# Placement of the cluster-assignments load in the sync engine's queue, relative to the expert page buffers and the delta loads

A Trainium2 kernel in raw Bass, reviewed for correctness before it was run.

## The reference

~~~python
import numpy as np
import jax
import jax.numpy as jnp
def _softmax(x, axis=-1):
    return jax.nn.softmax(x, axis=axis)
def _gelu(x):
    return jax.nn.gelu(x, approximate=True)
def _silu(x):
    return jax.nn.silu(x)
def _sigmoid(x):
    return jax.nn.sigmoid(x)
def _layernorm(x, axis=-1, eps=1e-05):
    m = jnp.mean(x, axis=axis, keepdims=True)
    v = jnp.var(x, axis=axis, keepdims=True)
    return (x - m) / jnp.sqrt(v + eps)
def _scatter_add(tgt, idx, src, axis=0):
    return tgt.at[idx].add(src)
def _segment_sum(src, seg, n):
    return jax.ops.segment_sum(src, seg, n)
kernel_name = 'mk_adaln_ffn_d2_seqx_r8_a4c9dd'
def setup_inputs(seed: int=0):
    np.random.seed(seed)
    _w = jnp.asarray
    def _rec_inputs():
        import jax
        import jax.numpy as jnp
        _rk = jax.random.key(seed)
        x = -0.0003929 + 0.9999 * jax.random.normal(jax.random.fold_in(_rk, 1), (128, 32, 512), jnp.float32)
        _lenS = 32 - jax.random.randint(jax.random.fold_in(_rk, 7), (128,), 0, max(1, 32 // 4) + 1, jnp.int32)
        _lenS2 = 32 - jax.random.randint(jax.random.fold_in(_rk, 8), (128,), 0, max(1, 32 // 4) + 1, jnp.int32)
        itok_B_78_3631 = jax.random.randint(jax.random.fold_in(_rk, 11), (128,), 78, 454, jnp.int32)
        itok_B_3_7 = jax.random.randint(jax.random.fold_in(_rk, 12), (128,), 3, 8, jnp.int32)
        return (x, itok_B_78_3631, itok_B_3_7)
    x, itok_B_78_3631, itok_B_3_7 = _rec_inputs()
    def _L0_cond_setup():
        import math
        import jax, jax.numpy as jnp
        import numpy as np
        B, H, N, L = (16, 32, 64, 512)
        DT_MIN, DT_MAX = (0.001, 0.1)
        def _get_kernel(log_dt, C, log_A_real, A_imag, length):
            dt = jnp.exp(log_dt)
            Cc = C[..., 0] + 1j * C[..., 1]
            A = -jnp.exp(log_A_real) + 1j * A_imag
            dtA = A * dt[:, None]
            Ct = Cc * (jnp.exp(dtA) - 1.0) / A
            P = dtA[:, :, None] * jnp.arange(length, dtype=jnp.float32)
            K = 2.0 * jnp.einsum('hn,hnl->hl', Ct, jnp.exp(P)).real
            return K
        key = jax.random.key(seed)
        ks = jax.random.split(key, 5)
        u = jax.random.normal(ks[0], (B, H, L), dtype=jnp.float32)
        log_dt = jax.random.uniform(ks[1], (H,), dtype=jnp.float32) * (math.log(DT_MAX) - math.log(DT_MIN)) + math.log(DT_MIN)
        C = jax.random.normal(ks[2], (H, N, 2), dtype=jnp.float32)
        log_A_real = jnp.log(0.5 * jnp.ones((H, N), dtype=jnp.float32))
        A_imag = math.pi * jnp.broadcast_to(jnp.arange(N, dtype=jnp.float32), (H, N))
        D = jax.random.normal(ks[3], (H,), dtype=jnp.float32)
        length = jax.random.randint(ks[4], (B,), 1, L + 1, dtype=jnp.int32)
        return {'u': u, 'log_dt': log_dt, 'C': C, 'log_A_real': log_A_real, 'A_imag': A_imag, 'D': D, 'length': length}
    _L0_cond_all = _L0_cond_setup()
    _L0_cond_in = {k: v for k, v in _L0_cond_all.items() if k in ('log_dt', 'C', 'log_A_real', 'A_imag', 'D')}
    del _L0_cond_all
    def _L0_ffn_setup():
        import jax, jax.numpy as jnp
        import numpy as np
        TOP_K = 2
        SCALING = 32.0 / 64.0
        key = jax.random.key(seed)
        ks = jax.random.split(key, 6)
        Bsz, S, Din, Dout, R, E = (4, 256, 512, 512, 64, 16)
        x = jax.random.normal(ks[0], (Bsz, S, Din), dtype=jnp.float32)
        base_w = jax.random.normal(ks[1], (Dout, Din), dtype=jnp.float32) * 0.02
        base_b = jax.random.normal(ks[2], (Dout,), dtype=jnp.float32) * 0.02
        A = jax.random.normal(ks[3], (R, Din), dtype=jnp.float32) * (1.0 / np.sqrt(Din))
        B = jax.random.normal(ks[4], (E, Dout, R), dtype=jnp.float32) * 0.02
        router_w = jax.random.normal(ks[5], (E, Din), dtype=jnp.float32) * 0.02
        return {'x': x, 'base_w': base_w, 'base_b': base_b, 'A': A, 'B': B, 'router_w': router_w}
    _L0_ffn_all = _L0_ffn_setup()
    _L0_ffn_in = {k: v for k, v in _L0_ffn_all.items() if k in ('base_w', 'base_b', 'A', 'B', 'router_w')}
    del _L0_ffn_all
    def _L1_cond_setup():
        import jax, jax.numpy as jnp
        import numpy as np
        MAX_LORAS, OUT, IN = (8, 512, 512)
        B, S = (4, 256)
        key = jax.random.key(seed)
        k1, k2, k3 = jax.random.split(key, 3)
        x = jax.random.normal(k1, (B, S, IN), dtype=jnp.float32)
        weight = jax.random.normal(k2, (MAX_LORAS, OUT, IN), dtype=jnp.float32) * 0.02
        adapter_ids = jax.random.randint(k3, (B,), 0, MAX_LORAS, dtype=jnp.int32)
        return {'x': x, 'weight': weight, 'adapter_ids': adapter_ids}
    _L1_cond_all = _L1_cond_setup()
    _L1_cond_in = {k: v for k, v in _L1_cond_all.items() if k in ('weight',)}
    del _L1_cond_all
    def _L1_ffn_setup():
        import jax, jax.numpy as jnp
        import numpy as np
        IN_F = 512
        OUT_F = 512
        N_CLUSTERS = 64
        THRESHOLD = 0.01
        TEMPERATURE = 0.1
        BATCH, SEQ = (4, 256)
        key = jax.random.key(seed)
        k1, k2, k3, k4, k5 = jax.random.split(key, 5)
        s = 1.0 / np.sqrt(IN_F)
        return {'input': jax.random.normal(k1, (BATCH, SEQ, IN_F), dtype=jnp.float32), 'weight': jax.random.normal(k2, (OUT_F, IN_F), dtype=jnp.float32) * s, 'bias': jax.random.uniform(k3, (OUT_F,), dtype=jnp.float32, minval=-s, maxval=s), 'centroids': jax.random.normal(k4, (N_CLUSTERS, IN_F), dtype=jnp.float32) * s, 'assignments': jax.random.randint(k5, (OUT_F,), 0, N_CLUSTERS, dtype=jnp.int32)}
    _L1_ffn_all = _L1_ffn_setup()
    _L1_ffn_in = {k: v for k, v in _L1_ffn_all.items() if k in ('weight', 'bias', 'centroids', 'assignments')}
    del _L1_ffn_all
    return {'x': x, 'itok_B_78_3631': itok_B_78_3631, 'itok_B_3_7': itok_B_3_7, 'L0_cond_log_dt': _L0_cond_in['log_dt'], 'L0_cond_C': _L0_cond_in['C'], 'L0_cond_log_A_real': _L0_cond_in['log_A_real'], 'L0_cond_A_imag': _L0_cond_in['A_imag'], 'L0_cond_D': _L0_cond_in['D'], 'L0_ffn_base_w': _L0_ffn_in['base_w'], 'L0_ffn_base_b': _L0_ffn_in['base_b'], 'L0_ffn_A': _L0_ffn_in['A'], 'L0_ffn_B': _L0_ffn_in['B'], 'L0_ffn_router_w': _L0_ffn_in['router_w'], 'L1_cond_weight': _L1_cond_in['weight'], 'L1_ffn_weight': _L1_ffn_in['weight'], 'L1_ffn_bias': _L1_ffn_in['bias'], 'L1_ffn_centroids': _L1_ffn_in['centroids'], 'L1_ffn_assignments': _L1_ffn_in['assignments']}
def reference(x, itok_B_78_3631, itok_B_3_7, L0_cond_log_dt, L0_cond_C, L0_cond_log_A_real, L0_cond_A_imag, L0_cond_D, L0_ffn_base_w, L0_ffn_base_b, L0_ffn_A, L0_ffn_B, L0_ffn_router_w, L1_cond_weight, L1_ffn_weight, L1_ffn_bias, L1_ffn_centroids, L1_ffn_assignments):
    import jax
    import jax.numpy as jnp
    def _L0_cond_ref(u, log_dt, C, log_A_real, A_imag, D, length):
        import math
        import jax, jax.numpy as jnp
        import numpy as np
        B, H, N, L = (16, 32, 64, 512)
        DT_MIN, DT_MAX = (0.001, 0.1)
        def _get_kernel(log_dt, C, log_A_real, A_imag, length):
            dt = jnp.exp(log_dt)
            Cc = C[..., 0] + 1j * C[..., 1]
            A = -jnp.exp(log_A_real) + 1j * A_imag
            dtA = A * dt[:, None]
            Ct = Cc * (jnp.exp(dtA) - 1.0) / A
            P = dtA[:, :, None] * jnp.arange(length, dtype=jnp.float32)
            K = 2.0 * jnp.einsum('hn,hnl->hl', Ct, jnp.exp(P)).real
            return K
        Bq, Hq, Lq = u.shape
        K = _get_kernel(log_dt, C, log_A_real, A_imag, Lq)
        n = 2 * Lq
        kf = jnp.fft.rfft(K, n=n)
        uf = jnp.fft.rfft(u, n=n)
        y = jnp.fft.irfft(uf * kf[None], n=n)[..., :Lq]
        y = y + u * D[:, None]
        mask = (jnp.arange(Lq)[None, :] < length[:, None]).astype(u.dtype)
        return y * mask[:, None, :]
    def _L0_ffn_ref(x, base_w, base_b, A, B, router_w):
        import jax, jax.numpy as jnp
        import numpy as np
        TOP_K = 2
        SCALING = 32.0 / 64.0
        base_out = jnp.einsum('bsi,oi->bso', x, base_w) + base_b
        res_hidden = jnp.einsum('bsi,ri->bsr', x, A)
        logits = jnp.einsum('bsi,ei->bse', x, router_w)
        probs = jax.nn.softmax(logits, axis=-1)
        topw, topi = jax.lax.top_k(probs, TOP_K)
        topw = topw / (jnp.sum(topw, axis=-1, keepdims=True) + 1e-06)
        num_experts = B.shape[0]
        combine = jnp.sum(jax.nn.one_hot(topi, num_experts, dtype=x.dtype) * topw[..., None], axis=-2)
        delta = jnp.einsum('bse,bsr,eor->bso', combine, res_hidden, B)
        return base_out + delta * SCALING
    def _L1_cond_ref(x, weight, adapter_ids):
        import jax, jax.numpy as jnp
        import numpy as np
        MAX_LORAS, OUT, IN = (8, 512, 512)
        B, S = (4, 256)
        w = weight[adapter_ids]
        return jnp.einsum('bsi,boi->bso', x, w)
    def _L1_ffn_ref(input, weight, bias, centroids, assignments):
        import jax, jax.numpy as jnp
        import numpy as np
        IN_F = 512
        OUT_F = 512
        N_CLUSTERS = 64
        THRESHOLD = 0.01
        TEMPERATURE = 0.1
        BATCH, SEQ = (4, 256)
        shape = input.shape
        x = input.reshape(-1, shape[-1])
        dots = jax.nn.softmax(x @ centroids.T / TEMPERATURE, axis=-1)
        hits = dots > THRESHOLD
        query_sel = jnp.any(hits, axis=1)
        cluster_sel = jnp.any(hits, axis=0)
        row_sel = cluster_sel[assignments]
        dense = x @ weight.T + bias
        out = jnp.where(query_sel[:, None] & row_sel[None, :], dense, jnp.zeros((), dense.dtype))
        return out.reshape(*shape[:-1], -1)
    x = x + _L0_ffn_ref(_L0_cond_ref(x, L0_cond_log_dt, L0_cond_C, L0_cond_log_A_real, L0_cond_A_imag, L0_cond_D, itok_B_78_3631), L0_ffn_base_w, L0_ffn_base_b, L0_ffn_A, L0_ffn_B, L0_ffn_router_w)
    x = x + _L1_ffn_ref(_L1_cond_ref(x, L1_cond_weight, itok_B_3_7), L1_ffn_weight, L1_ffn_bias, L1_ffn_centroids, L1_ffn_assignments)
    return x
_drawn_inputs = setup_inputs
def setup_inputs(seed=0):
    import zlib
    import numpy as np
    out = dict(_drawn_inputs(seed))
    spreads = {'L0_cond_log_A_real': (-0.6931471824645996, 0.594)}
    factors = {'L0_ffn_base_b': 3.262, 'L1_ffn_bias': 2.863}
    for name, (base, spread) in spreads.items():
        noise = np.random.default_rng([zlib.crc32(name.encode()), seed]).standard_normal(out[name].shape)
        drawn = base * np.exp(spread * noise) if base else spread * noise
        out[name] = jnp.asarray(drawn.astype(out[name].dtype))
    for name, factor in factors.items():
        out[name] = (out[name] * factor).astype(out[name].dtype)
    return out
~~~

## The kernel before

This version failed with a data race:

~~~text
RaceCondition: Single-core race (core 0)
WRITE(centroids_then_assignments) without proper synchronization with prior op READ(centroids_then_assignments) which is PE instruction #1919, but this WRITE is only synchronized with PE instructions through #1902. The current op is SDMA packets on HWDGE queue of SP (qSPDynamicHW) engines 0,1,2,3,4,5,6,7,8,9,10,11,12,13,14,15 (#168 on engine 0).
Prior Instruction I-9094 :  PE Matmult wait:S[gatedT_lo]>=16 out=[dt.float32@work1_set:[[512, 64], [1, 128]]] in=[dt.float32@ident_set:[[128, 128], [1, 128]], dt.float32@centroids_then_assignments_set:[[512, 128], [1, 64]]] start_tensor_calc=True stop_tensor_calc=True is_transpose=True tile_size=(128, 64) tile_position=(0, 0) 
Current Instruction I-1119 :  SP DMACopy wait:S[merged_c_in_psum]>=8 out=[dt.int32@centroids_then_assignments_set:[[512, 64], [1, 512]]] in=[dt.int32@in_L1_ffn_assignments_dram_set:[[0, 64], [1, 512]]] queue=qSPDynamicHW mode=Copy oob_is_err=True cce_op=AluOpType.bypass single_packet=False ant_dge_precooked=False  update:S[assignments_loaded]+=16
~~~

Parts that the change does not touch are left out, as marked.

~~~python
import math
from contextlib import ExitStack
import concourse.bass as bass
from concourse import mybir
P = 128
B, H, L = 128, 32, 512
LB = L // P
NM = 64
E, R = 16, 64
AR = R + E
IDS = 8
C = 64
GH = 4
NG = H // GH
XB = 3
TB = 4
NT = B // TB + IDS - 1
TD = 6
TK = 3
NTD = 40
NS = -(-NT // TD)
PAIRS = NT // 3
XR = 4
DR = 2
RB = 6
FA, FB = 16, 32
KPITCH = L + P
SCALING = 0.5
MAGIC = 1.5 * 2.0 ** 23
TURN = 6.283185
DOTS = 6
NWT = LB + 1
PREP = [("expert", e) for e in range(E)] + [("ffn", k) for k in range(LB)] + [("centroids", 0)]
HW = L // 2 + AR // 2
REC = R + 1
PLACES = B * H + P
NQ = 2
LISTS = E
SB = 4
SLOTS = 80
NBATCH = SLOTS // SB
DL = 6
PTS = 6
NMERGE = LB * IDS
ORDER = (4, 5, 6, 7, 0, 1, 2, 3)
MERGE_BATCH = [1, 2, 4, 5, 7, 8, 10, 11, 13, 14, 16, 17]
NM2 = len(MERGE_BATCH)
MERGE_TILE = [-1] * 3 + [3 * p for p in range(PAIRS) for _ in range(1 + (p in (3, 8)))] + [NT] * 2
MERGE_TURN = [None] * NM2 + MERGE_TILE
assert len(MERGE_TURN) == NMERGE
IDLE = 8
UNUSED = (96, 2000)
FILLS = [(1, 0), (8, 1), (8, 9)]
FILL = 17
SPARES = FILL * P
D_ROWS = NQ * B * H + SPARES + IDLE * P
REC_ROWS = LISTS * PLACES + IDLE * P
F32 = mybir.dt.float32
F32R = mybir.dt.float32r
I32 = mybir.dt.int32
BF16 = mybir.dt.bfloat16
U32 = mybir.dt.uint32
ALU = mybir.AluOpType
ACT = mybir.ActivationFunctionType
AX = mybir.AxisListType.X
def build(nc, x, lengths, adapter_ids, log_dt, ssm_c, log_a_real, a_imag, ssm_d, base_w, base_b,
          lora_a, lora_b, router_w, cond_w, ffn_w, ffn_bias, centroids, assignments, out):
    ctx = ExitStack()
    def sem(name):
        return ctx.enter_context(nc.semaphore(name))
    def alloc(stack, name, shape, dt=F32):
        return stack.enter_context(nc.sbuf_tensor(name, shape, dt))
    k_dram = nc.dram_tensor("k_rev", (2, H, KPITCH), F32, kind="Internal").ap()
    x1_dram = nc.dram_tensor("x1_base_sorted", (B * H, L), F32, kind="Internal").ap()
    d_dram = nc.dram_tensor("expert_deltas_sorted", (D_ROWS, L), F32, kind="Internal").ap()
    x1_tile = nc.dram_tensor("x1_by_tile", (NT, P, L), F32, kind="Internal").ap()
    rec_dram = nc.dram_tensor("gated_by_expert", (REC_ROWS, REC), F32, kind="Internal").ap()
    with ctx:
        ident = alloc(ctx, "ident", [P, P])
        tile_id = alloc(ctx, "tile_adapter", [1, NTD], I32)
        tile_src = alloc(ctx, "tile_of_part", [1, NTD], I32)
        sort_row = alloc(ctx, "sorted_row", [P, NG], U32)
        slot_off = alloc(ctx, "slot_threshold_added", [P, NTD])
# ... lines 84 to 119 left out
        ones_b = alloc(l0, "ones_b", [P, P], BF16)
        row_id = alloc(l0, "delta_row_of_head", [P, H, NQ], I32)
        s_n = alloc(l0, "slot_counts", [P, E])
        s_ni = alloc(l0, "slot_counts_i", [P, E], I32)
        s_pages = alloc(l0, "slot_pages", [P, E])
        s_tri = alloc(l0, "experts_ahead", [P, E, E])
# ... lines 126 to 135 left out
        s_e = alloc(l0, "slot_expert_numbers", [P, E])
        page_row = alloc(l0, "page_of_slot", [1, P], I32)
        exp_row = alloc(l0, "expert_of_slot", [1, P], I32)
        f_sel = alloc(l0, "list_of_fill", [P, LISTS])
        f_pr = alloc(l0, "fill_products", [P, LISTS])
        f_at = alloc(l0, "fill_start", [P, 1])
        f_i = alloc(l0, "fill_start_i", [P, 2], I32)
        f_s = alloc(l0, "fill_start_f", [P, 2])
        f_end = alloc(l0, "fill_end", [P, 1])
# ... lines 145 to 189 left out
        k_zero = carve(P, H)
        len_i = carve(B).bitcast(I32)
        len_f = carve(B)
        pos = carve(LB)
        spaces, off = [sorting[:, :]], [0]
        quad = carve(TB * P).rearrange("p (q r h) -> p q r h", q=TB, r=TB)
        ids_ri = carve(B).bitcast(I32)
        ids_ci = carve(1).bitcast(I32)
        ids_r = carve(B)
        ids_c = carve(2)
# ... lines 200 to 209 left out
        hi_tile = carve(IDS)
        shift_i = carve(IDS).bitcast(I32)
        n_parts = carve(IDS)
        first_part = carve(IDS)
        oh_at = carve(IDS)
        place = carve(8)
        place_i = carve(1).bitcast(I32)
        first_of = carve(2)
        g_iota = carve(NG)
# ... lines 219 to 256 left out
        cidx = alloc(fold, "cluster_index", [C, 1])
        onehot = wide[0:C, :]
        fold.close()
        rows = [w_id[:, n, :] for n in range(LB)] + [rows2[:, n, :] for n in range(2)]
# ... lines 261 to 277 left out
        def bank(name):
            return ctx.enter_context(nc.psum_tensor(name, [P, 512], F32))
        accp = [ctx.enter_context(nc.psum_tensor(f"acc{j}", [P, 2, 512], F32)) for j in range(GH // 2)]
# ... lines 281 to 367 left out
        s_l1l = sem("ffn_bias_loaded")
        s_asg = sem("assignments_loaded")
        s_l1c = sem("layer1_consts")
        s_xr = [sem(f"base_rows_loaded_{n}") for n in range(XR)]
# ... lines 372 to 381 left out
        dt_sh = sem("dots_shifted_ready")
        dt_exp = sem("dots_exp_ready")
        cnt_ps = sem("hit_counts_in_psum")
        cs_rdy = sem("cluster_sel_ready")
        rs_ps = sem("row_sel_in_psum")
        s_rl = [sem(f"rows_loaded_{n}") for n in range(RB)]
        xe_ps = sem("x1T_in_psum")
        xe_hi = sem("x1T_hi")
        xe_lo = sem("x1T_lo")
        ft_ps = sem("dense_in_psum")
        ft_ev = sem("dense_evacuated")
        ft_sel = sem("dense_selected")
        o_rdy = sem("out_tile_ready")
        row_rdy = sem("out_rows_of_tile_ready")
        s_out = [sem(f"out_stored_{n}") for n in range(RB)]
        block = ctx.enter_context(nc.Block())
        def weight_out(k, part):
            if k < LB:
                return wa[part][:, k, :, 0:L // 2]
            return wa[part][:, :, :, L // 2:HW]
        def weight_in_psum(k, cols):
            src = acc[k % GH][:, 0:cols]
            if k < LB:
                return src.rearrange("p (h c) -> p h c", h=2)
            return src.rearrange("p (k h c) -> p k h c", k=LB, h=2)
        def prep_lows(t):
            return sum(kind != "centroids" for kind, n in PREP[:t])
        def stores_of(n, ring):
            return 16 * len(range(n, NT, ring))
        def merged(m):
            return ORDER[m // LB], m % LB
        def merge_bank(m):
            return bb[m % 2][:, :] if m < NM2 else acc[m % LB]
        def merges_at(t):
            return [m for m in range(NM2, NMERGE) if MERGE_TURN[m] == t]
        class Chain:
            def __init__(self, eng, s, base=0):
                self.eng, self.s, self.base, self.n = eng, s, base, 0
                self.others = {}
            def after(self, ins, other=None):
                if other is not None:
                    self.others[other.name] = self.others.get(other.name, 0) + 1
                    ins.then_inc(other, 1)
                    self.eng.wait_ge(other, self.others[other.name])
                    return
                self.n += 1
                ins.then_inc(self.s, 1)
                self.eng.wait_ge(self.s, self.base + self.n)
        def load_x(sp, n, i, g):
            sp.dma_start(xg[n][:, i, :], x[:, bass.ds(GH * g + i, 1), :].rearrange("b h l -> b (h l)")
                         ).then_inc(s_x[n], 16)
        hankel = bass.AP(k_dram.tensor, 0, [[1, P], [H * KPITCH, 2], [KPITCH, H], [1, L]])
        def load_hankel(sp, g, i):
            src = hankel[:, :, bass.ds(GH * g + i, 1), :].rearrange("p s h l -> p s (h l)")
            sp.dma_start(sk[i][:, :, :].bitcast(F32), src).then_inc(s_sk[i], 16)
        rec_pages = rec_dram.rearrange("(t p) c -> t p c", p=P)
        def load_page(eng, s):
            page = eng.value_load(page_row[0:1, s:s + 1], min_val=0, max_val=REC_ROWS // P - 1)
            eng.dma_start(pt[s // SB % PTS][:, s % SB, :], rec_pages[bass.ds(page, 1), :, :]
                          .rearrange("t p c -> (t p) c")).then_inc(s_pt[s // SB % PTS], 16)
        @block.sync
        def _(sp):
            def twice(t):
                return bass.AP(t.tensor, 0, [[NM, H], [0, 2], [1, NM]])
            sp.dma_start(modes[:, 0, :], twice(log_a_real)).then_inc(s_par, 16)
            sp.dma_start(modes[:, 1, :], twice(a_imag)).then_inc(s_par, 16)
            sp.dma_start(c_raw, ssm_c).then_inc(s_par, 16)
            sp.dma_start(dt_bc, bass.AP(log_dt.tensor, 0, [[0, P], [1, H]])).then_inc(s_par, 16)
            sp.dma_start(len_i, bass.AP(lengths.tensor, 0, [[0, P], [1, B]])).then_inc(s_len, 16)
            sp.dma_start(ids_ri, bass.AP(adapter_ids.tensor, 0, [[0, P], [1, B]])).then_inc(s_ids, 16)
            sp.dma_start(ids_ci, adapter_ids.rearrange("(b a) -> b a", a=1)).then_inc(s_ids, 16)
            sp.dma_start(w_id[:, :, :], base_w.rearrange("(a p) l -> p a l", p=P)).then_inc(s_w0l, 16)
            sp.dma_start(ar_raw[0:R, :], lora_a).then_inc(s_arl, 16)
            sp.dma_start(ar_raw[R:AR, :], router_w).then_inc(s_arl, 16)
            for i in range(GH):
                load_x(sp, 0, i, 0)
            sp.wait_ge(s_cst, 1)
            sp.dma_start(d_add[FA - 1:FA, :], ssm_d.rearrange("(a h) -> a h", a=1)).then_inc(s_db, 16)
            sp.dma_start(b0_bc[:, :], bass.AP(base_b.tensor, 0, [[0, P], [1, L]])).then_inc(s_db, 16)
            for a in range(4):
                sp.dma_start(b_raw[:, a, :, :], lora_b[:, P * a:P * a + P, :].rearrange("e p r -> p e r")
                             ).then_inc(s_bl, 16)
            cw = cond_w.rearrange("e (a p) k -> e p a k", p=P)
            sp.wait_ge(s_rev, 4)
            sp.dma_start(w_id[:, :, :], ffn_w.rearrange("(a p) o -> p a o", p=P)).then_inc(s_fwl, 16)
            sp.dma_start(cent_raw, centroids).then_inc(s_fwl, 16)
            sp.wait_ge(s_klo, 1)
            for n in range(2):
                dst = bass.AP(k_dram.tensor, n * H * KPITCH, [[FB, FA], [KPITCH, H], [1, FB]])
                sp.dma_start(dst, k_split[n].bitcast(F32)).then_inc(s_kst, 16)
                dst0 = bass.AP(k_dram.tensor, n * H * KPITCH + L, [[KPITCH, H], [1, P]])
                sp.dma_start(dst0, k_zero).then_inc(s_kst, 16)
            sp.wait_ge(s_kst, 64)
            for i in range(GH):
                load_hankel(sp, 0, i)
            for g in (1, 2):
                for i in range(GH):
                    load_x(sp, g, i, g)
            for g in range(1, NG):
                if g >= NG - 3:
                    if g == NG - 3:
                        sp.wait_ge(t_rdy, 5)
                        sp.wait_ge(pr_ps, E)
                    sp.dma_start(raw[g - NG + 4][:, :, :], cw[g - NG + 4, :, :, :]).then_inc(s_raw[g - NG + 4], 16)
                for i in range(GH):
                    sp.wait_ge(y_ps, GH * g + i - GH + 1)
                    load_hankel(sp, g, i)
                    if i == 1 and XB <= g + 1 < NG:
                        sp.wait_ge(x1_st[(g + 1) % XB], 16 * ((g + 1) // XB))
                        for i2 in range(GH):
                            load_x(sp, (g + 1) % XB, i2, g + 1)
            sp.wait_ge(s_wps, NWT)
            sp.wait_ge(pr_ps, len(PREP))
            sp.dma_start(raw[0][:, :, :], cw[0, :, :, :]).then_inc(s_raw[0], 16)
            for e in range(4, IDS):
                sp.wait_ge(mc_ps, e - 3)
                sp.dma_start(raw[e % 4][:, :, :], cw[e, :, :, :]).then_inc(s_raw[e % 4], 16)
            def load_block(m):
                e, k = merged(m)
                if m >= 2:
                    sp.wait_ge(cw_lo, m - 1)
                sp.dma_start(w_blk[m % 2], cw[e, :, :, P * k:P * k + P].rearrange("a p k -> p a k")
                             ).then_inc(s_raw[m % 2], 16)
            sp.wait_ge(mc_ps, 6)
            for m in range(2):
                load_block(m)
            sp.wait_ge(tb_rdy, 2)
            sp.wait_ge(s_fill, 16 + 16 * len(FILLS))
            for n in range(2):
                sp.wait_ge(s_rec[n], 16 * GH * NQ * NG // 2)
            for b in range(NBATCH):
                if b >= PTS:
                    for s in range(SB * (b - PTS), SB * (b - PTS) + SB):
                        sp.wait_ge(s_add[s % DL], 16 * (s // DL + 1))
                for j in range(SB - 1):
                    load_page(sp, SB * b + j)
                for m in range(2, NM2 + 2):
                    if (PTS - 1 if m < 4 else MERGE_BATCH[m - 4] + 5) == b:
                        load_block(m)
            sp.wait_ge(mc_ps, IDS)
            sp.dma_start(onehot.bitcast(I32), bass.AP(assignments.tensor, 0, [[0, C], [1, L]])).then_inc(s_asg, 16)
            x1_parts = x1_dram.rearrange("(t p) l -> t p l", p=P)
            d_parts = d_dram[0:NQ * B * H, :].rearrange("(q t p) l -> t p q l", q=NQ, p=P)
            def load_base(t):
                part = sp.value_load(tile_src[0:1, t:t + 1], min_val=0, max_val=B // TB - 1)
                sp.dma_start(xr[t % XR], x1_parts[bass.ds(part, 1), :, :].rearrange("t p l -> (t p) l")
                             ).then_inc(s_xr[t % XR], 16)
                return part
            def load_deltas(t, part):
                sp.dma_start(dr[t % DR], d_parts[bass.ds(part, 1), :, :, :].rearrange("t p q l -> (t p) q l")
                             ).then_inc(s_dr[t % DR], 16)
            for n in range(XB):
                sp.wait_ge(x1_st[n], 16 * len(range(n, NG, XB)))
            parts = [load_base(t) for t in range(XR - 1)]
            for n in range(DL):
                sp.wait_ge(s_add[n], 16 * len(range(n, SLOTS, DL)))
            for t in range(DR):
                load_deltas(t, parts[t])
            for t in range(NT):
                sp.wait_ge(x1_sum, t + 1)
                sp.dma_start(x1_tile[t, :, :], xr[t % XR]).then_inc(s_xst[t % XR], 16)
                if t + DR < NT:
                    load_deltas(t + DR, parts[t + DR])
                if t + XR - 1 < NT:
                    if t:
                        sp.wait_ge(s_xst[(t - 1) % XR], 16 * ((t - 1) // XR + 1))
                        sp.wait_ge(xd_ps, t)
                    parts.append(load_base(t + XR - 1))
                for m in range(NM2 + 2, NMERGE):
                    if max(MERGE_TURN[m - 2] - 5, 0) == t:
                        load_block(m)
            def load_rows(t, n):
                sp.dma_start(rows[n], x1_tile[bass.ds(t, 1), :, :].rearrange("t p l -> (t p) l")).then_inc(s_rl[n], 16)
            for n in range(XR):
                sp.wait_ge(s_xst[n], stores_of(n, XR))
            sp.wait_ge(cw_lo, LB * IDS)
            for n in range(RB):
                load_rows(n, n)
            sp.wait_ge(m_ps, LB * IDS)
            sp.dma_start(b1_bc[:, :], bass.AP(ffn_bias.tensor, 0, [[0, P], [1, L]])).then_inc(s_l1l, 16)
            with sp.Fori(1, NT // RB) as c:
                for n in range(RB):
                    sp.wait_ge(o_rdy, RB * c + n + 1)
                    load_rows(RB * c + n, n)
            for t in range(NT // RB * RB, NT):
                sp.wait_ge(o_rdy, t + 1)
                load_rows(t, t % RB)
            for n in range(RB):
                sp.wait_ge(s_out[n], 16 * len(range(n, NT, RB)))
        S = {name: small[:, k, :] for k, name in enumerate(
            "dt ear th nal tu tr t0 ea tnh sn sh em1 t1 t2 t3 er1 ei den rden gr gi cr ci k1 k2 u32 r32 t32".split())}
        def bc(t, n):
            return t.rearrange("p (h o) -> p h o", o=1).broadcast_to([P, H, n])
        def row(t, n):
            return t.rearrange("p (o b) -> p o b", o=1).broadcast_to([P, H, n])
        @block.gpsimd
        def _(pool):
            g = nc.gpsimd
            pool.sem_inc(o_rdy, RB)
            chain = Chain(pool, s_pool)
            imprecise = dict(allow_small_or_imprecise_dtypes=True)
            chain.after(g.memset(ident[:, :], 0.0))
            chain.after(g.affine_select(out=ident[:, :], in_=ident[:, :], compare_op=ALU.not_equal, fill=1.0, base=0,
                            pattern=[[-1, P]], channel_multiplier=1), s_id)
            chain.after(g.memset(d_add, 0.0))
            chain.after(g.memset(phase_off[0:NM, :], 0.25), s_cst)
            chain.after(g.memset(phase_off[NM:P, :], 0.0), s_cst)
            chain.after(g.iota(bval, [[-1, FB]], base=FB - 1, channel_multiplier=0, **imprecise), s_cst)
            chain.after(g.iota(aval, [[-1, FA]], base=FA - 1, channel_multiplier=0, **imprecise), s_cst)
            chain.after(g.iota(pos, [[P, LB]], base=P - 1, channel_multiplier=-1, **imprecise), s_cst)
            chain.after(g.memset(k_zero, 0.0))
            chain.after(g.iota(iota_e[:, :], [[-1, E]], base=E, channel_multiplier=0, **imprecise), s_cst)
            def slot_constants():
                chain.after(g.memset(rpos[:, :, :, :], 1.0))
                tri32 = rpos[:, :, :, :].rearrange("p i q e -> p (i q e)")
                chain.after(g.tensor_copy(ones_b[:, :], tri32))
                chain.after(g.affine_select(out=tri32, in_=tri32, compare_op=ALU.is_ge, fill=0.0, base=-1,
                                            pattern=[[1, P]], channel_multiplier=-1))
                chain.after(g.tensor_copy(tri[:, :], tri32))
                chain.after(g.memset(rcomb[:, GH, :], 0.0))
                chain.after(g.iota(level0[:, :], [[PLACES, E]], base=0, channel_multiplier=0, **imprecise))
                chain.after(g.tensor_copy(level[:, :], level0[:, :]), rt_rdy)
                chain.after(g.memset(s_tri[:, :, :], 1.0))
                chain.after(g.affine_select(out=s_tri[:, :, :], in_=s_tri[:, :, :], compare_op=ALU.is_ge, fill=0.0,
                                            base=-1, pattern=[[1, E], [-1, E]], channel_multiplier=0), rt_rdy)
                chain.after(g.iota(s_e[:, :], [[1, E]], base=0, channel_multiplier=0, **imprecise), rt_rdy)
                chain.after(g.iota(s_num[:, :], [[0, 1]], base=0, channel_multiplier=1, **imprecise), rt_rdy)
                chain.after(g.iota(s_page0[:, :], [[PLACES // P, E]], base=0, channel_multiplier=0, **imprecise), rt_rdy)
                chain.after(g.memset(f_sel[:, :], 1.0))
                chain.after(g.affine_select(out=f_sel[:, :], in_=f_sel[:, :], compare_op=ALU.is_ge, fill=0.0, base=0,
                                            pattern=[[-(P // LISTS), LISTS]], channel_multiplier=1))
                chain.after(g.affine_select(out=f_sel[:, :], in_=f_sel[:, :], compare_op=ALU.is_ge, fill=0.0,
                                            base=P // LISTS - 1, pattern=[[P // LISTS, LISTS]], channel_multiplier=-1),
                            rt_rdy)
                chain.after(g.iota(f_pr[:, :], [[-(P // LISTS), LISTS]], base=0, channel_multiplier=1, **imprecise),
                            rt_rdy)
                chain.after(g.memset(pad[:, :, :], 0.0))
                pad_row = pad[:, :, R].bitcast(I32)
                chain.after(g.iota(idle[:, :, R].bitcast(I32), [[P, IDLE]], base=NQ * B * H + SPARES, channel_multiplier=1))
                g.dma_start(rec_dram[LISTS * PLACES:REC_ROWS, :].rearrange("(t p) c -> p t c", p=P), idle
                            ).then_inc(s_fill, 16)
                pool.wait_ge(s_fill, 16)
                chain.after(g.iota(pad_row, [[1, FILL]], base=NQ * B * H, channel_multiplier=FILL))
            chain.after(g.iota(iota8, [[1, IDS]], base=0, channel_multiplier=0, **imprecise), s_sort)
            chain.after(g.memset(low, 1.0))
            chain.after(g.affine_select(out=low, in_=low, compare_op=ALU.is_ge, fill=0.0, base=-1, pattern=[[-1, B]],
                            channel_multiplier=1), s_sort)
            chain.after(g.memset(tri8, 1.0))
            chain.after(g.affine_select(out=tri8, in_=tri8, compare_op=ALU.is_ge, fill=0.0, base=-1,
                            pattern=[[1, IDS], [-1, IDS]], channel_multiplier=0), s_sort)
            chain.after(g.iota(slot_v, [[1, TB], [TB, NTD]], base=0, channel_multiplier=0, **imprecise), s_sort)
            chain.after(g.iota(g_iota, [[1, NG]], base=0, channel_multiplier=0, **imprecise), s_sort)
            chain.after(g.iota(h_iota, [[1, H], [B * H, NQ]], base=0, channel_multiplier=0, **imprecise), s_sort)
            chain.after(g.iota(quad, [[0, TB], [0, TB], [0, H]], base=1, channel_multiplier=1, **imprecise))
            chain.after(g.affine_select(out=quad, in_=quad, compare_op=ALU.is_equal, fill=0.0, base=0,
                            pattern=[[1, TB], [-1, TB], [0, H]], channel_multiplier=0), s_sort)
            for q in range(TB):
                chain.after(g.iota(h_less[H * q:H * q + H, :], [[0, 1]], base=-H, channel_multiplier=1,
                       **imprecise), s_sort)
                chain.after(g.memset(pad_add[H * q:H * q + H, :], float((B + 1 + q) * H)), s_sort)
            pool.wait_ge(s_t0, 1)
            g.tensor_tensor(v_mag, bc(S["nal"], FB), row(bval, FB), ALU.mult).then_inc(s_mag, 1)
            g.tensor_tensor(a_mag, bc(S["nal"], FA), row(aval, FA), ALU.mult).then_inc(s_mag, 1)
            pool.wait_ge(s_mags, 4)
            pool.wait_ge(s_sin, 4)
            g.tensor_tensor(v_ph, v_ph, v_mag, ALU.mult).then_inc(s_v, 1)
            pool.wait_ge(s_w0l, 16)
            for a in range(4):
                g.tensor_copy(w_rev[:, a, :].rearrange("p (k q) -> p k q", q=P),
                              w_id[:, a, :].rearrange("p (k q) -> p k q", q=P)[:, :, ::-1]).then_inc(s_rev, 1)
            pool.wait_ge(s_arl, 32)
            g.tensor_copy(ar_rev.rearrange("p (k q) -> p k q", q=P),
                          ar_raw.rearrange("p (k q) -> p k q", q=P)[:, :, ::-1]).then_inc(s_rev, 1)
            slot_constants()
            def y_low(h):
                pool.wait_ge(y_hi, h + 1)
                g.tensor_tensor(yT[h % 2][1][:, :, :], y32[h % 2][:, :, :], yT[h % 2][0][:, :, :].bitcast(F32),
                                ALU.subtract).then_inc(y_lo, 1)
            last_row = pool.to_reg(B * H - 1)
            last_group = pool.to_reg(B * NG - 1)
            last_place = pool.to_reg(REC_ROWS - 1)
            last_fill = {n: pool.to_reg(REC_ROWS // n - 1) for n in (1, 8)}
            last_d = pool.to_reg(D_ROWS - 1)
            x1_groups = x1_dram.rearrange("(b i) l -> b (i l)", i=GH)
            def store_x1(gr):
                pool.wait_ge(x1_rdy, GH * gr + GH)
                if gr == 0:
                    pool.wait_ge(t_rdy, 1)
                g.indirect_dma_start(x1_groups, bass.IndirectOffsetOnAxis(ap=sort_row[:, gr:gr + 1], axis=0),
                                     xg[gr % XB][:, :, :].rearrange("p i l -> p (i l)"), None, bounds_check=last_group,
                                     oob_is_err=False).then_inc(x1_st[gr % XB], 16)
            def record_rows(gr):
                if gr == 0:
                    pool.wait_ge(rid_rdy, 1)
                if gr >= 2:
                    pool.wait_ge(s_rec[gr % 2], 16 * GH * NQ * (gr // 2))
                g.tensor_copy(rec[gr % 2][:, :, :, R].bitcast(I32),
                              row_id[:, GH * gr:GH * gr + GH, :]).then_inc(id_rdy, 1)
            def store_records(gr, first, last):
# ... lines 681 to 684 left out
                for m in range(first, last):
                    g.indirect_dma_start(rec_dram, bass.IndirectOffsetOnAxis(ap=place_u[gr % 2][:, m:m + 1], axis=0),
                                         both[:, m, :], None, bounds_check=last_place, oob_is_err=False
                                         ).then_inc(s_rec[gr % 2], 16)
# ... lines 689 to 704 left out
            for m, (n, at) in enumerate(FILLS):
                g.indirect_dma_start(rec_dram.rearrange("(t n) c -> t (n c)", n=n),
                                     bass.IndirectOffsetOnAxis(ap=f_row[:, m:m + 1], axis=0),
                                     pad[:, at:at + n, :].rearrange("p j c -> p (j c)"), None,
                                     bounds_check=last_fill[n], oob_is_err=False).then_inc(s_fill, 16)
            store_x1(NG - 1)
            for s in range(SLOTS):
                b, j = s // SB, s % SB
                pool.wait_ge(d_ev[j], b + 1)
                to_row = pt[b % PTS][:, j, R:REC].bitcast(U32)
                g.indirect_dma_start(d_dram, bass.IndirectOffsetOnAxis(ap=to_row, axis=0), dl[s % DL],
                                     None, bounds_check=last_d, oob_is_err=True).then_inc(s_add[s % DL], 16)
            pool.wait_ge(t_rdy, 5)
# ... lines 718 to 728 left out
            def next_row(t, n, stores):
                if not (isinstance(stores, int) and stores == 0):
                    pool.wait_ge(s_out[n], 16 * stores)
                g.tensor_copy(row_now[n][:, :], slot_row[:, bass.ds(t, 1)]).then_inc(row_rdy, 1)
            def finish(t, n, loads):
                pool.wait_ge(ft_sel, t + 1)
# ... lines 735 to 738 left out
                next_row(t + 1, (n + 1) % RB, loads - 1 + (n + 1) // RB)
                g.indirect_dma_start(out_rows, bass.IndirectOffsetOnAxis(ap=row_now[n][:, 0:1], axis=0),
                                     outt[n], None, bounds_check=last_row, oob_is_err=False
                                     ).then_inc(s_out[n], 16)
# ... lines 743 to 908 left out
        def _(dve):
# ... lines 910 to 1296 left out
            def merge_out(m):
                merged_low(m)
                if m + 2 < NMERGE:
                    split_low(m + 2)
            dve.wait_ge(s_asg, 16)
            v.tensor_copy(onehot, onehot.bitcast(I32)).then_inc(cs_rdy, 1)
            for m in merges_at(-1):
                merge_out(m)
            dve.wait_ge(s_l1c, 3)
            dve.wait_ge(cs_rdy, 1)
            v.tensor_scalar(onehot, onehot, cidx[:, 0:1], None, ALU.is_equal).then_inc(cs_rdy, 1)
            x_low(0, 0, xd_hi, xd_lo)
            for p in range(PAIRS):
# ... lines 1310 to 1343 left out
            def select(t, n):
# ... lines 1345 to 1347 left out
                dve.wait_ge(o_rdy, t + 1)
                v.scalar_tensor_tensor(dsel[n][:, :], dense[n % 2][:, :], query[:, bass.ds(t, 1)],
                                       rowsel[:, :], ALU.mult, ALU.mult).then_inc(ft_sel, 1)
            with dve.Fori(0, NT // RB) as c:
# ... lines 1352 to 1354 left out
            for t in range(NT // RB * RB, NT):
                if t + 1 < NT:
                    x_low(t + 1, (t + 1) % 2, xe_hi, xe_lo)
                select(t, t % RB)
        @block.tensor
        def _(pe):
            mm = nc.tensor.matmul
            pe.wait_ge(s_id, 1)
            pe.wait_ge(s_stk, 4)
            for q in range(4):
                last = nc.tensor.transpose(bb[0][:, H * q:H * q + H], modes[:, q, :], ident[0:H, 0:H])
            last.then_inc(s_parP, 1)
            def weight(k):
# ... lines 1368 to 1376 left out
                for s, at in src:
                    rows, cols = s.shape[0], s.shape[1]
                    last = nc.tensor.transpose(bank[0:cols, at:at + rows], s, ident[0:rows, 0:rows])
                last.then_inc(s_wps, 1)
            for k in range(GH):
# ... lines 1382 to 1391 left out
            def u_transpose(h):
# ... lines 1393 to 1396 left out
                for k in range(LB):
                    last = nc.tensor.transpose(wb[0][:, P * k:P * k + P], xg[gr % XB][:, i, P * k:P * k + P],
                                               ident[:, :])
                last.then_inc(u_ps, 1)
# ... lines 1401 to 1413 left out
            def prepare(t):
# ... lines 1415 to 1418 left out
                if kind == "expert":
                    pe.wait_ge(s_bl, 64)
                    for a in range(4):
                        last = nc.tensor.transpose(bb[1][0:R, P * a:P * a + P], b_raw[:, a, n, :], ident[:, :])
                elif kind == "ffn":
                    pe.wait_ge(s_fwl, 32)
                    for a in range(4):
                        last = nc.tensor.transpose(bb[1][:, P * a:P * a + P], w_id[:, a, P * n:P * n + P], ident[:, :])
                else:
                    for a in range(LB):
                        last = nc.tensor.transpose(bb[1][:, C * a:C * a + C], cent_raw[:, P * a:P * a + P],
                                                   ident[0:C, 0:C])
                last.then_inc(pr_ps, 1)
# ... lines 1432 to 1512 left out
            def transpose_gated(b):
# ... lines 1514 to 1516 left out
                for j in range(SB):
                    last = nc.tensor.transpose(wb[b % 2][0:R, P * j:P * j + P], pt[b % PTS][:, j, 0:R], ident[:, :])
                last.then_inc(tp_ps, 1)
            def experts(b):
# ... lines 1521 to 1523 left out
                for j in range(SB):
# ... lines 1525 to 1528 left out
                    mm(acc[j], gh[b % 2][:, P * j:P * j + P],
                       bw[:, bass.ds(e, 1), :].rearrange("p e f -> p (e f)"), start=True, stop=False)
                    mm(acc[j], gl[b % 2][0:R, P * j:P * j + P],
                       bw[0:R, bass.ds(e, 1), :].rearrange("p e f -> p (e f)"), start=False, stop=True
                       ).then_inc(e_ps, 1)
            pe.wait_ge(tb_rdy, 2)
# ... lines 1535 to 1543 left out
            def transpose_rows(src, bank):
                for k in range(LB):
                    last = nc.tensor.transpose(wb[bank][:, P * k:P * k + P], src[:, P * k:P * k + P], ident[:, :])
                return last
            def transpose_x1(t):
# ... lines 1549 to 1553 left out
            def dots_tile(t):
# ... lines 1555 to 1562 left out
                for a in range(2):
                    cols = 2 * C if a == 0 else C
                    for k in range(LB):
                        last = mm(bank[:, at:at + cols], xts[t % 2][a][:, k, :],
                                  mc[:, bass.ds(ad, 1), k, 0:cols].rearrange("p e f -> p (e f)"),
                                  start=(a == k == 0), stop=(a == 1 and k == LB - 1))
                last.then_inc(dm_ps, 1)
# ... lines 1570 to 1594 left out
            pe.wait_ge(cs_rdy, 3)
            mm(bb[1][:, :], csel[:, :], onehot, start=True, stop=True).then_inc(rs_ps, 1)
            pe.wait_ge(m_lo, LB * IDS)
            pe.wait_ge(cs_rdy, 4)
            def dense_tile(t, n, loads):
# ... lines 1600 to 1605 left out
                pe.wait_ge(ft_ev, t + 1)
                e = pe.value_load(tile_id[0:1, bass.ds(t, 1)], min_val=0, max_val=IDS - 1)
                steps = [(a, b, k) for a, b in ((0, 0), (0, 1), (1, 0)) for k in range(LB)]
                for s in steps:
                    a, b, k = s
                    m = mm(db[n][:, :], xts[n % 2][a][:, k, :],
                           mw[b][:, bass.ds(e, 1), k, :].rearrange("p e f -> p (e f)"),
                           start=s == steps[0], stop=s == steps[-1])
                m.then_inc(ft_ps, 1)
# ... lines 1615 to 1619 left out
_INS = ["x", "itok_B_78_3631", "itok_B_3_7", "L0_cond_log_dt", "L0_cond_C", "L0_cond_log_A_real", "L0_cond_A_imag",
        "L0_cond_D", "L0_ffn_base_w", "L0_ffn_base_b", "L0_ffn_A", "L0_ffn_B", "L0_ffn_router_w",
        "L1_cond_weight", "L1_ffn_weight", "L1_ffn_bias", "L1_ffn_centroids", "L1_ffn_assignments"]
_OUTS = [((B, H, L), "float32")]
def kernel(**inputs):
# ... lines 1625 to 1630 left out
    for name in _INS:
        a = _np.ascontiguousarray(inputs[name])
        arrays[f"in_{name}_dram"] = a
        args.append(nc.dram_tensor(f"in_{name}_dram", a.shape, _mybir.dt.from_np(a.dtype), kind="ExternalInput").ap())
    for i, (shape, dtype) in enumerate(_OUTS):
        dt = _mybir.dt.from_np(_np.dtype(dtype))
        args.append(nc.dram_tensor(f"out_{i}_dram", shape, dt, kind="ExternalOutput").ap())
# ... lines 1638 to 1642 left out
~~~

## The change

The layer-1 cluster assignments are broadcast over 64 partitions into `onehot`, a view of the `wide` buffer. That buffer holds the centroids first, then a page buffer of the expert phase. The load moves from just after the last page loads to just after the waits on all expert-delta stores and the first two `load_deltas`. By then every transpose and scatter that used the page buffer is complete, while the vector engine still gets the assignments before the layer-1 tile loop.

~~~diff
--- before.py
+++ after.py
@@ -518,9 +518,8 @@
                 for m in range(2, NM2 + 2):
                     if (PTS - 1 if m < 4 else MERGE_BATCH[m - 4] + 5) == b:
                         load_block(m)
             sp.wait_ge(mc_ps, IDS)
-            sp.dma_start(onehot.bitcast(I32), bass.AP(assignments.tensor, 0, [[0, C], [1, L]])).then_inc(s_asg, 16)
             x1_parts = x1_dram.rearrange("(t p) l -> t p l", p=P)
             d_parts = d_dram[0:NQ * B * H, :].rearrange("(q t p) l -> t p q l", q=NQ, p=P)
             def load_base(t):
                 part = sp.value_load(tile_src[0:1, t:t + 1], min_val=0, max_val=B // TB - 1)
@@ -536,8 +535,9 @@
             for n in range(DL):
                 sp.wait_ge(s_add[n], 16 * len(range(n, SLOTS, DL)))
             for t in range(DR):
                 load_deltas(t, parts[t])
+            sp.dma_start(onehot.bitcast(I32), bass.AP(assignments.tensor, 0, [[0, C], [1, L]])).then_inc(s_asg, 16)
             for t in range(NT):
                 sp.wait_ge(x1_sum, t + 1)
                 sp.dma_start(x1_tile[t, :, :], xr[t % XR]).then_inc(s_xst[t % XR], 16)
                 if t + DR < NT:
~~~

## The check

The check is the build for the chip, then a run in the instruction-level simulator with its race detector on. The run must end, and the outputs must be finite and agree with the reference within bounds. The ways it can end:

A. it passes
B. a data race: two accesses to the same memory (SBUF, PSUM or DRAM) that nothing orders, a PSUM bank conflict among them
C. a semaphore race: a wait that different increments can meet, or an increment or clear that is not ordered with a wait and can change what the wait sees
D. deadlock or hang: instructions wait on each other for ever, whether the build finds the cycle, the simulator stops, or the run times out
E. NaN or inf turns up in an output or on the way
F. wrong values: finite, but they differ from the reference by more than the check allows
G. a read of memory that was never written or still holds another tile's data, or an access out of bounds
H. the build refuses the kernel: no space, an operand or instruction that the hardware rules do not allow, or a check of the builder such as low-precision accumulation
I. the chip stops the program with an error

## The review, before the run

**The reported conflict.** The racing read is a PE transpose with `gatedT_lo>=16`, output in `work1` and a `[128, 64]` input of row pitch 512 in `centroids_then_assignments`. This fits `transpose_gated(b)` reading `pt[b % PTS][:, j, 0:R]` at an odd batch, most likely b = 17. That gives 17 % 6 = 5, so `pt[5]` appears to live in `wide`. Batch 17 is the last of 0..19 to use index 5.

In the old position, SP had waited only for slots of batches up to 13, through `range(SB * (b - PTS), ...)` at b = 19. Nothing ordered it after batch 17.

**The new order.** The DMA now follows `sp.wait_ge(s_add[n], 16 * len(range(n, SLOTS, DL)))`.
- 80 slots over six semaphores give 14, 14, 13, 13, 13, 13 stores. Pool issues exactly 80, one increment of 16 each, so the waits ask for every store.
- Slot s of batch b is issued after `pool.wait_ge(d_ev[j], b + 1)`. `d_ev` follows evacuation of the expert matmul (`e_ps`), which consumes the transposed page.
- Slots 68..71 cover batch 17. The chain is transpose, `tp_ps`, split, `experts`, `e_ps`, `d_ev`, scatter, `s_add`, SP.
- The scatter's offset operand `pt[b % PTS][:, j, R:REC]` is also in the page buffer; `s_add` is that DMA's own completion.
- Page-load writes into the buffer precede the transposes that consume them, so the same chain covers write after write.
- The centroid transposes are older still: SP passes `sp.wait_ge(pr_ps, len(PREP))` before any page load.

**Deadlock from the later issue.** DVE stops at `dve.wait_ge(s_asg, 16)`. Between the old and new positions SP waits only on `x1_st` and `s_add`.
- `x1_st` comes from Pool's `store_x1`, the last of which precedes its slot loop.
- `s_add` needs all evacuations. DVE's share must precede the `s_asg` wait in its stream. That code is not shown, but the shown text places the wait after the expert section and just before the pair loop.
- The DMA precedes `sp.wait_ge(x1_sum, t + 1)`, so no tile-loop wait stands in front of it.
- `merge_out(12)` needs block 14, loaded by SP at t = 0 after `x1_sum >= 1`. That dependency is unchanged, and the `s_asg` DMA is already queued by then.
- At t = 0 SP loads blocks 14 to 18. Block 18 needs `cw_lo >= 17`, reached by `split_low(16)` in `merge_out(14)`. Those merges run after `s_asg` and do not need SP beyond block 16.

**Counts.** `s_asg` still has one DMA of 16 against one wait of 16. `cs_rdy` is untouched: the int-to-float copy, the comparison, then the later increments that PE waits for at 3 and 4. No other wait on `s_asg` is visible.

**Values and shapes.** Source, destination `[64, 512]`, dtype view and in-place conversion are the same. `onehot` is consumed only after `s_asg` and `cs_rdy`. No later write to `wide` is visible.

**PSUM.** No bank assignment changes. `bb[1]` still receives the row selection after `pe.wait_ge(cs_rdy, 3)`.

**Least trusted place.** The three early `load_base` calls still run before the `s_add` waits. If an `xr` buffer shared bytes with a late page buffer, the old race could have stopped the run before that one showed. The layout of `xr` and the other `pt` entries is omitted; only the `wide` alias is evidenced. The run after the old failure point is also unproved for this version. A smaller doubt is whether all DVE evacuations really precede the `s_asg` wait.

Chances: A 0.82, B 0.08, C 0.01, D 0.04, E 0.005, F 0.025, G 0.01, H 0.005, I 0.005.

Forecast: A.

## The result

The version deadlocked.

~~~text
DeadlockException: Deadlock detected!
simulate(): machine quiescent with 18 timeline(s) still parked — deadlock:
  core 0 I-1281: parked on SemWait { wait: SyncWait { sync_type: semaphore, id: 200, ant_name: Some("cond_w_lo"), wait_mode: sem_ge_imm, wait_value: Some(20), wait_reg: None }, receive_overhead_ns: 0 }
  core 0 I-2535: parked on SemWait { wait: SyncWait { sync_type: semaphore, id: 215, ant_name: Some("deltas_loaded_1"), wait_mode: sem_ge_imm, wait_value: Some(64), wait_reg: None }, receive_overhead_ns: 35 }
  core 0 I-2537: parked on DeviceAcquire { device: Engine { engine: Pool, component: WAIT_STAGE }, role: OTHER, parts: DeviceParts { mask: 65535, mode: 0 } }
  core 0 I-2539: parked on DeviceAcquire { device: Engine { engine: Pool, component: WAIT_STAGE }, role: OTHER, parts: DeviceParts { mask: 65535, mode: 0 } }
  core 0 I-3761: parked on SemWait { wait: SyncWait { sync_type: semaphore, id: 222, ant_name: Some("dots_x1T_in_psum"), wait_mode: sem_ge_imm, wait_value: Some(8), wait_reg: None }, receive_overhead_ns: 8 }
  core 0 I-3763: parked on DeviceAcquire { device: Engine { engine: Activation, component: WAIT_STAGE }, role: OTHER, parts: DeviceParts { mask: 65535, mode: 0 } }
  core 0 I-3765: parked on DeviceAcquire { device: Engine { engine: Activation, component: WAIT_STAGE }, role: OTHER, parts: DeviceParts { mask: 65535, mode: 0 } }
  core 0 I-5371: parked on SemWait { wait: SyncWait { sync_type: semaphore, id: 223, ant_name: Some("dots_x1T_hi"), wait_mode: sem_ge_imm, wait_value: Some(8), wait_reg: None }, receive_overhead_ns: 7 }
  core 0 I-5373: parked on DeviceAcquire { device: Engine { engine: DVE, component: WAIT_STAGE }, role: OTHER, parts: DeviceParts { mask: 65535, mode: 0 } }
  core 0 I-5375: parked on DeviceAcquire { device: Engine { engine: DVE, component: WAIT_STAGE }, role: OTHER, parts: DeviceParts { mask: 65535, mode: 0 } }
  core 0 I-5377: parked on DeviceAcquire { device: Engine { engine: DVE, component: WAIT_STAGE }, role: OTHER, parts: DeviceParts { mask: 65535, mode: 0 } }
  core 0 I-5379: parked on DeviceAcquire { device: Engine { engine: DVE, component: WAIT_STAGE }, role: OTHER, parts: DeviceParts { mask: 65535, mode: 0 } }
  core 0 I-5381: parked on DeviceAcquire { device: Engine { engine: DVE, component: WAIT_STAGE }, role: OTHER, parts: DeviceParts { mask: 65535, mode: 0 } }
  core 0 I-5383: parked on DeviceAcquire { device: Engine { engine: DVE, component: WAIT_STAGE }, role: OTHER, parts: DeviceParts { mask: 65535, mode: 0 } }
[cut]
~~~

## The repair

A later version passed the same check. Against the failing version:

~~~diff
--- before.py
+++ after.py
@@ -406,18 +406,21 @@
             return src.rearrange("p (k h c) -> p k h c", k=LB, h=2)
         def prep_lows(t):
             return sum(kind != "centroids" for kind, n in PREP[:t])
         def stores_of(n, ring):
             return 16 * len(range(n, NT, ring))
         def merged(m):
             return ORDER[m // LB], m % LB
         def merge_bank(m):
             return bb[m % 2][:, :] if m < NM2 else acc[m % LB]
+        def block_turn(m):
+            turn = MERGE_TURN[m - 4]
+            return 0 if turn in (None, -1) else turn + 3
         def merges_at(t):
             return [m for m in range(NM2, NMERGE) if MERGE_TURN[m] == t]
         class Chain:
             def __init__(self, eng, s, base=0):
                 self.eng, self.s, self.base, self.n = eng, s, base, 0
                 self.others = {}
             def after(self, ins, other=None):
                 if other is not None:
                     self.others[other.name] = self.others.get(other.name, 0) + 1
@@ -494,19 +497,19 @@
             sp.wait_ge(pr_ps, len(PREP))
             sp.dma_start(raw[0][:, :, :], cw[0, :, :, :]).then_inc(s_raw[0], 16)
             for e in range(4, IDS):
                 sp.wait_ge(mc_ps, e - 3)
                 sp.dma_start(raw[e % 4][:, :, :], cw[e, :, :, :]).then_inc(s_raw[e % 4], 16)
             def load_block(m):
                 e, k = merged(m)
                 if m >= 2:
                     sp.wait_ge(cw_lo, m - 1)
-                sp.dma_start(w_blk[m % 2], cw[e, :, :, P * k:P * k + P].rearrange("a p k -> p a k")
+                sp.dma_start(w_blk[m % 2], cw[e, :, :, P * k:P * k + P]
                              ).then_inc(s_raw[m % 2], 16)
             sp.wait_ge(mc_ps, 6)
             for m in range(2):
                 load_block(m)
             sp.wait_ge(tb_rdy, 2)
             sp.wait_ge(s_fill, 16 + 16 * len(FILLS))
             for n in range(2):
                 sp.wait_ge(s_rec[n], 16 * GH * NQ * NG // 2)
             for b in range(NBATCH):
@@ -542,19 +545,19 @@
                 sp.dma_start(x1_tile[t, :, :], xr[t % XR]).then_inc(s_xst[t % XR], 16)
                 if t + DR < NT:
                     load_deltas(t + DR, parts[t + DR])
                 if t + XR - 1 < NT:
                     if t:
                         sp.wait_ge(s_xst[(t - 1) % XR], 16 * ((t - 1) // XR + 1))
                         sp.wait_ge(xd_ps, t)
                     parts.append(load_base(t + XR - 1))
                 for m in range(NM2 + 2, NMERGE):
-                    if max(MERGE_TURN[m - 2] - 5, 0) == t:
+                    if block_turn(m) == t:
                         load_block(m)
             def load_rows(t, n):
                 sp.dma_start(rows[n], x1_tile[bass.ds(t, 1), :, :].rearrange("t p l -> (t p) l")).then_inc(s_rl[n], 16)
             for n in range(XR):
                 sp.wait_ge(s_xst[n], stores_of(n, XR))
             sp.wait_ge(cw_lo, LB * IDS)
             for n in range(RB):
                 load_rows(n, n)
             sp.wait_ge(m_ps, LB * IDS)
~~~

## Which parts matter

Each of these was run through the same check:

- only the part of the repair at lines 415 to 415 (from `def merges_at(t):`) of the failing version: deadlocked, as before
- only the part of the repair at lines 503 to 503 (from `sp.dma_start(w_blk[m % 2], cw[e, :, :, P * k:P * k + P].rearrange("a p`) of the failing version: deadlocked, as before
- the repair without its part at lines 503 to 503 (from `sp.dma_start(w_blk[m % 2], cw[e, :, :, P * k:P * k + P].rearrange("a p`) of the failing version: gave wrong values ("output 0 (128, 32, 512): relative error 5.997e-01 (under 2e-2 is asked for); farthest at (117, 9, 214): 2.404618978500366 for -2.1537461280822754")
- the repair without its part at lines 551 to 551 (from `if max(MERGE_TURN[m - 2] - 5, 0) == t:`) of the failing version: deadlocked, as before

## Why

**The fault.** The sync engine waits for the release of a weight-block buffer earlier in its tile loop than it issues the loads that the release depends on. The lines are `if max(MERGE_TURN[m - 2] - 5, 0) == t:` and, inside `load_block`, `sp.wait_ge(cw_lo, m - 1)`.

**What `load_block(m)` waits for.** `cw_lo >= m - 1` needs `split_low(m - 2)`. By `merge_out`, which calls `split_low(m + 2)`, that happens in `merge_out(m - 4)`. The wait therefore follows `MERGE_TURN[m - 4]`, but the load is placed by `MERGE_TURN[m - 2]`.

**The table.** NT is 39 and PAIRS is 13. From index 15, `MERGE_TURN` runs 0, 3, 6, 9, 9, 12, 15 and so on, with 24 also doubled. Usually two entries span 6 turns, so subtracting 5 lands one turn after the awaited merge. Around a doubled turn they span only 3, so the load lands two turns before it. Block 21 is the first such case: `MERGE_TURN[19] - 5` is 4, while `merge_out(17)` has turn 6. Blocks 22, 27 and 28 have the same gap.

**Code order and the cycle.**
- SP at t = 4 issues `load_deltas(6)` and `load_base(7)`, then block 20. It parks in `load_block(21)` on `cond_w_lo` >= 20. `load_deltas(7)` comes later, at t = 5.
- `deltas_loaded_1` counts tiles 1, 3, 5 and 7, at 16 each. The parked wait for 64 is therefore for tile 7, the load SP has not issued.
- Activation is parked on `dots_x1T_in_psum` >= 8 and DVE on `dots_x1T_hi` >= 8, which is tile 7 if each counts once per tile.
- DVE is in order and `cw_lo` is still below 20, so `merge_out(17)` stands after that DVE wait.

SP waits for DVE's later merge. DVE waits, through Activation, PE and the tile-7 sum, for SP's later delta load.

**The change itself.** Moving the assignments load did not create the cycle, because the diff leaves the schedule alone. The earlier version stopped at the race first. The repair keeps the load where it was moved, so the move stands.

**The repair.** `block_turn` keys on `MERGE_TURN[m - 4]` and returns 0 for None or -1, otherwise that turn plus 3. Block 21 moves to t = 9, by which time SP has issued deltas up to tile 11. From turn 0 up to turn 36 at most two merges share a turn, so from block 17 on a block loads no later than the turn of `merge_out(m - 2)`, which splits it. Blocks 14 to 16 load at t = 0, as before, for merges of turn -1. This is a cure: the wait stays and its place becomes consistent.

Both the definition and its use are needed. The definition alone deadlocks, and the repair without line 551 deadlocks.

**A second fault.** Line 503 has nothing to do with the deadlock; alone it still deadlocks. `cw` is already laid out as `e p a k`, so `.rearrange("a p k -> p a k")` on its slice swaps partitions and row blocks. Without this part the run ends with wrong values, relative error 5.997e-01. The passing version needs it too.

**Not settled.** The DVE pair loop and the shape of `w_blk` are left out. The exact line order inside turn 6 is inferred from the parked waits.

## On a chip

It would hang on a chip as well: the cycle follows from each engine's program order and the wait values, and no timing breaks it. This rests on the code and the parked waits. The Trainium skill's page "Debugging Trainium Hangs" lists an unsatisfiable set of semaphore waits as a cause of kernel hangs, while a run on a chip is not shown.

## The review in hindsight

The check that stopped short is "At t = 0 SP loads blocks 14 to 18. Block 18 needs `cw_lo >= 17`, reached by `split_low(16)` in `merge_out(14)`." The arithmetic is right, but it was done for the first trip only. The later trips were not worked out.

Carrying it on would have given block 19 at t = 1 against turn 0, block 20 at t = 4 against turn 3, and block 21 at t = 4 against turn 6. All the lines for this are printed: `MERGE_TILE` with its `(1 + (p in (3, 8)))`, the condition with `- 5`, the `cw_lo` wait and `merge_out`. At t = 4 the deltas reach only tile 6, which already made a wait on turn 6 suspect. That DVE needs tile 7 first lies in omitted lines, so certainty was not available there.

The review's deadlock section asked mainly whether the moved load could block something, and it followed the block loads through t = 0 alone. Its own remark that "The run after the old failure point is also unproved for this version" pointed at the right region, yet D got only 0.04.

Its shape check covered `onehot` alone. The dimension order in `load_block`, visible from `cw`, was not examined; it hid a second fault.

## What to carry to other kernels

When a run stopped early and a change removes that stop, the code behind it is unproved: check it over every trip, not only near the edit. For a prefetch inside a loop, tabulate for each item the trip that issues it and the trip of the event its buffer-reuse wait needs, especially where a schedule has doubled entries. With a fixed lead derived from the regular spacing, the margin between the two can turn negative there. Once a deadlock is cured, compare values again, since it can hide a layout error.
